# A change to a kernel

A Trainium2 kernel in Tile. Each change is traced through the code before it is run; then its result is given, and at the end why.

## The inputs

From the reference program:

~~~python
kernel_name = 'mk_recurrent_d1_jaxref_r4_78e0d2'
~~~

The reference program's inputs, by name, type and shape:

~~~text
L0_attn_x: float32 [8, 512, 512]
L0_attn_Wq: float32 [512, 512]
L0_attn_Wk: float32 [512, 512]
L0_attn_Wv: float32 [512, 512]
L0_attn_Wo: float32 [512, 512]
L0_attn_Wg1: float32 [512, 32]
L0_attn_Wg2: float32 [32, 512]
L0_attn_norm_weight: float32 [512]
L0_ffn_gate_w: float32 [16, 512]
L0_ffn_Wg: float32 [16, 512, 128]
L0_ffn_Wu: float32 [16, 512, 128]
L0_ffn_Wd: float32 [16, 128, 512]
L0_ffn_sWg: float32 [512, 128]
L0_ffn_sWu: float32 [512, 128]
L0_ffn_sWd: float32 [128, 512]
L0_ffn_shared_gate_w: float32 [512, 1]
~~~

## The kernel

This version passes the check below. Parts that the changes do not touch are left out, as marked.

~~~python
from contextlib import ExitStack
import numpy as np
import concourse.bass as bass
import concourse.tile as tile
from concourse import mybir
from concourse._compat import with_exitstack
F32 = mybir.dt.float32
F32R = mybir.dt.float32r
F16 = mybir.dt.float16
BF16 = mybir.dt.bfloat16
I32 = mybir.dt.int32
U32 = mybir.dt.uint32
AF = mybir.ActivationFunctionType
ALU = mybir.AluOpType
AX = mybir.AxisListType
P = 128
B, N, D = 8, 512, 512
T = B * N
NT = T // P
H, HD = 16, 32
G, HG = 4, 4
C = 128
NC = N // C
KC = D // P
E, F, TOPK = 16, 128, 4
DW = D + E
RK = HD
LN_EPS, RMS_EPS = 1e-5, 1e-6
# ... lines 29 to 43 stand in the diff
    c = {}
    lam = -(f(2.0) ** (f(-8.0) * (np.arange(H, dtype=f) + f(1.0)) / f(H))).astype(f)
    i = np.arange(C, dtype=f)
    diff = i[None, :] - i[:, None]
    dec = np.exp(lam[None, :, None] * np.maximum(diff, f(0.0))[:, None, :])
    c["dmask"] = np.where(diff[:, None, :] >= 0, dec, f(0.0))
    dq = np.exp(lam[:, None] * (i[None, :] + f(1.0)))
    c["dq"] = np.repeat(dq.reshape(G, HG, 1, C), HD, axis=2).reshape(G, P, C).transpose(1, 0, 2)
    c["dk"] = np.exp(lam[None, :] * (f(C) - f(1.0) - i[:, None]))
    lc = np.exp(lam * f(C))
    c["lamc"] = np.repeat(lc.reshape(G, HG, 1), HD, axis=2).reshape(G, P).T
    half = HD // 2
    theta = (f(BASE) ** (f(-2.0) * np.arange(half, dtype=f) / f(HD))).astype(f)
    ang = (np.arange(N, dtype=f)[None, :] * theta[:, None]).astype(f)
    c["cos"] = np.tile(np.cos(ang), (2 * HG, 1))
    c["sin"] = np.tile(np.concatenate([-np.sin(ang), np.sin(ang)], axis=0), (HG, 1))
    c["blk"] = np.kron(np.eye(HG), np.ones((HD, HD)))
    c["ident"] = np.eye(P)
    sel = np.zeros((P, G, 2, H))
    exp = np.zeros((NC, 2, H, G, P))
    for g in range(G):
# ... lines 65 to 78 left out
    c["count"] = np.tile(np.arange(NB)[None, :], (P, 1))
    return {k: np.ascontiguousarray(v.reshape(P, -1), dtype=f) for k, v in c.items()}
@with_exitstack
def tile_block(ctx: ExitStack, tc: tile.TileContext, a: dict, out: bass.AP):
    nc = tc.nc
    PSUM, DRAM = bass.MemoryType.PSUM, bass.MemoryType.DRAM
    x = a["x"]
    def pool(stack, name, bufs=1, **kw):
# ... lines 87 to 89 left out
    const = pool(ctx, "const")
    dram = pool(ctx, "dram", space=DRAM)
    xn_d = dram.tile([T, DW], F32, name="xn_d")
    sum_d = [dram.tile([T + P, D], F32, name=f"sum{u}_d") for u in range(2)]
    sig_d = dram.tile([B, P, G, N], F32, name="sig_d")
    on_d = dram.tile([B, P, G, N], F32, name="on_d")
# ... lines 96 to 101 left out
    def split(src, hi, lo, engine=None):
        high = nc.scalar.copy(hi, src)
        (engine or nc.vector).tensor_tensor(lo, src, raw(hi), ALU.subtract)
        return high
    latest = []
    def matmul3(ps, pairs, first=True, last=True):
        terms = [t for (sh, sl), (mh, ml) in pairs for t in ((sh, mh), (sh, ml), (sl, mh))]
        for n, (s, m) in enumerate(terms):
            latest[:] = [nc.tensor.matmul(
                ps, lhsT=s, rhs=m, start=(first and n == 0),
                stop=(last and n == len(terms) - 1))]
    def bank(p, name, tag=None):
        return p.tile([P, 512], F32, tag=tag or p.name, name=name)
    at1 = pool(ctx, "at1")
    at2 = pool(ctx, "at2", bufs=2)
    atp = pool(ctx, "atp", space=PSUM, bufs=2)
    asp = pool(ctx, "asp", space=PSUM, bufs=2)
    pha = ExitStack()
    pas = pool(pha, "pas")
# ... lines 121 to 156 stand in the diff
    shg = pas.tile([P, NT], F32, tag="shg", name="shg")
    def transposed(src, k, hi, lo, name):
        ps = bank(pab, f"psT_{name}_{k}", "tr")
        for t in range(NC):
            nc.tensor.transpose(
# ... lines 162 to 207 stand in the diff
        g1 = pax.tile([3 * RK, N], F32R, tag="g1", name=f"g1_{b}", bufs=1)
        nc.scalar.copy(g1, pr[: 3 * RK])
        lo2 = slice(RK, 2 * RK)
        nc.vector.tensor_tensor(g1[lo2], pr[lo2], raw(g1)[lo2], ALU.subtract)
        hh = pax.tile([P, N], F32R, tag="hh", name=f"shh_{b}", bufs=1)
        hl = pax.tile([P, N], F32R, tag="hl", name=f"shl_{b}", bufs=1)
        h = pax.tile([P, N], F32, tag="s", name=f"ss_{b}", bufs=1)
        nc.scalar.activation(h, pg, AF.Silu)
        nc.vector.tensor_tensor(h, h, pu, ALU.mult)
        split(h, hh, hl)
        pl = bank(pab, f"pl_{b}", "tr")
# ... lines 219 to 230 left out
        yield
        for g in range(G):
            sig = pax.tile([P, N], F32, tag="sig", name=f"sig_{b}_{g}")
            pgt = bank(pab, f"pgt_{b}_{g}", "pr")
# ... lines 235 to 237 left out
            nc.sync.dma_start(sig_d[b, :, g, :], sig)
        yield
        for t in range(NC):
            y = pax.tile([P, D], F32, tag="y", name=f"ysh_{b}_{t}")
            ts = slice(t * P, (t + 1) * P)
            py = bank(pab, f"psy_{b}_{t}", "p" + "gu"[t % 2])
            matmul3(py, [((hh[:, ts], hl[:, ts]), (sh_h[:, 2, :], sh_l[:, 2, :]))])
            nc.scalar.activation(y, py, AF.Copy, scale=sg[:, t : t + 1])
            r0 = b * N + t * P
            nc.sync.dma_start(sum_d[0][r0 : r0 + P, :], y)
        if b:
# ... lines 249 to 265 stand in the diff
        nc.vector.tensor_copy(mif, mi[:, :, :TOPK].rearrange("p i k -> p k i"))
        oh = rp.tile([P, TOPK, E, NT], F32, tag="oh", name="oh")
        for k in range(TOPK):
            nc.vector.tensor_tensor(
                oh[:, k], mif[:, k].unsqueeze(1).to_broadcast([P, E, NT]),
                count[:, :E].unsqueeze(2).to_broadcast([P, E, NT]), ALU.is_equal)
        zero = rp.tile([P, E * NT], F32, tag="zero", name="zero")
        nc.vector.memset(zero, 0.0)
        chosen = rp.tile([P, E * NT], BF16, tag="chosen", name="chosen")
        c2 = rp.tile([P, 2, E * NT], F32, tag="c2", name="c2")
        ohf = oh.rearrange("p k e i -> p k (e i)")
        nc.vector.tensor_tensor(c2, ohf[:, :2], ohf[:, 2:], ALU.add)
        nc.vector.tensor_tensor(chosen, c2[:, 0], c2[:, 1], ALU.add)
# ... lines 279 to 282 left out
        pw, pt = bank(pab, "r_pw", "pr"), bank(pab, "r_pt", "pg")
        nc.tensor.matmul(pt, lhsT=ones_h, rhs=chosen, start=True, stop=True)
        nc.tensor.matmul(pw, lhsT=before_h, rhs=chosen, start=True, stop=True)
        run = rp.tile([P, E, NT], F32, tag="run", name="run")
        runf = run.rearrange("p e i -> p (e i)")
        nc.vector.tensor_tensor_scan(runf, pt, zero, 0.0, ALU.add, ALU.add)
        upto = run[:, :, NT - 1]
# ... lines 290 to 334 stand in the diff
        rows = rp.tile([P, TOPK, NT], F32, tag="rows", name="rows")
        nc.vector.tensor_reduce(
            rows, ohr.rearrange("p k (e i) -> p k i e", i=NT), axis=AX.X, op=ALU.add)
        slot = rp.tile([P, TOPK, NT], I32, tag="slot", name="slot")
        nc.vector.tensor_copy(slot, rows)
        def weights_and_tiles():
            v = mx[:, :, :TOPK]
            wk_t = rp.tile([P, TOPK, NT], F32, tag="wk_t", name="wk_t")
            wki = wk_t.rearrange("p k i -> p i k")
            nc.vector.tensor_tensor(
                wki, v, mx[:, :, 0:1].to_broadcast([P, NT, TOPK]), ALU.subtract)
            nc.scalar.activation(wk_t, wk_t, AF.Exp)
            den = rp.tile([P, NT], F32, tag="den", name="den")
            nc.vector.tensor_reduce(den, wki, axis=AX.X, op=ALU.add)
            nc.vector.reciprocal(den, den)
            nc.vector.tensor_tensor(
                wk_t, wk_t, den.unsqueeze(1).to_broadcast([P, TOPK, NT]), ALU.mult)
            comb = rp.tile([P, NT, E], F32, tag="comb", name="comb")
            wsel = rp.tile([P, TOPK, E, NT], F32, tag="ohr", name="wsel")
            for k in range(TOPK):
                nc.vector.tensor_tensor(
                    wsel[:, k], oh[:, k], wk_t[:, k].unsqueeze(1).to_broadcast([P, E, NT]), ALU.mult)
# ... lines 357 to 393 stand in the diff
        nc.vector.tensor_scalar(part[:, 1], slf, P - 1, None, ALU.bitwise_and)
        pf = rp.tile([P, 2, TOPK * NT], F32, tag="pf", name="pf")
        nc.vector.tensor_copy(pf, part)
        nc.vector.tensor_scalar(pf[:, 1], pf[:, 1], -1.0, 0.5, ALU.mult, ALU.add)
        cnt = rp.tile([P, NB], F16, tag="cnt", name="cnt")
        nc.vector.tensor_copy(cnt, count)
        ptok = bank(pab, "r_tok", "pu")
        factors = {}
        lag = 2
        for i in range(NT + lag):
            if i < NT:
                factors[i] = []
                for k in range(TOPK):
                    col = k * NT + i
                    oa = rp.tile([P, NB], F16, tag="oa", name=f"oa_{i}_{k}", bufs=12)
                    nc.vector.tensor_scalar(
                        oa, cnt, pf[:, 0, col : col + 1], token[:, i : i + 1],
                        ALU.is_equal, ALU.mult)
                    ob = rp.tile([P, P], F16, tag="ob", name=f"ob_{i}_{k}", bufs=12)
                    nc.scalar.activation(
                        ob, count[:, :P], AF.Sign, bias=pf[:, 1, col : col + 1], scale=1.0)
                    factors[i].append((ob, oa))
            if i >= lag:
                with tc.issue_after(latest[-1].ins):
                    for k, (ob, oa) in enumerate(factors.pop(i - lag)):
                        nc.tensor.matmul(
                            ptok[:, :NB], lhsT=ob, rhs=oa, start=(i == lag and k == 0),
                            stop=(i == NT + lag - 1 and k == TOPK - 1))
            yield
            if i == NT // 4:
                weights_and_tiles()
                yield
        tsum = rp.tile([P, NB], F32, tag="tsum", name="tsum")
        nc.vector.tensor_copy(tsum, ptok[:, :NB])
        ptd = bank(pab, "r_tokd", "pr")
        nc.tensor.matmul(ptd[:, :NB], lhsT=steps, rhs=tsum, start=True, stop=True)
        v = rp.tile([P, NB], F32, tag="v", name="v")
        nc.vector.tensor_copy(v, ptd[:, :NB])
        pos = rp.tile([P, NB], F32, tag="pos", name="pos")
        nc.vector.tensor_scalar(pos, v, 0.0, None, ALU.is_gt)
        none = rp.tile([P, NB], F32, tag="none", name="none")
        nc.vector.tensor_scalar(none, v, 0.0, spill, ALU.is_equal, ALU.mult)
        nc.vector.tensor_tensor(v, v, pos, ALU.subtract)
        nc.vector.tensor_scalar(tok, v, float(T // 2), None, ALU.add)
# ... lines 438 to 452 stand in the diff
                for k in range(KC):
                    nc.tensor.transpose(
                        ps[:, k * P : (k + 1) * P], xb[:, k * P : (k + 1) * P], ident)
                ts = slice(t * P, (t + 1) * P)
# ... lines 457 to 462 stand in the diff
            pp = bank(atp, f"p{n}_{b}_{g}")
            matmul3(pp, [((wh[:, k, gs], wl[:, k, gs]), xT[k]) for k in range(KC)])
            s = at2.tile([P, N], F32, tag="s", name=f"s{n}_{b}_{g}")
            nc.scalar.activation(s, pp, AF.Silu)
            sw = at2.tile([P, N], F32, tag="sw", name=f"sw{n}_{b}_{g}")
            nc.vector.stream_shuffle(sw, s, SWAP)
            r = at2.tile([P, N], F32, tag=f"{n}T", name=f"{n}T_{b}_{g}")
            nc.gpsimd.tensor_tensor(r, s, cos, ALU.mult)
            (nc.gpsimd if b in POOL else nc.vector).tensor_tensor(sw, sw, sin, ALU.mult)
            (nc.gpsimd if b in POOL else nc.vector).tensor_tensor(r, r, sw, ALU.add)
            return r
        kT = project("k", 0)
        yield
        qT = project("q", 0)
        yield
        v = at1.tile([P, NC, D], F32, tag="v", name=f"v_{b}")
        wvh, wvl = wqkv["wv"]
        for t in range(NC):
            ts = slice(t * P, (t + 1) * P)
            pv = bank(atp, f"pv_{b}_{t}")
            matmul3(pv, [((xT[k][0][:, ts], xT[k][1][:, ts]), (wvh[:, k], wvl[:, k]))
                         for k in range(KC)])
            nc.scalar.copy(v[:, t, :], pv)
            if t % 2:
                yield
        for g in range(G):
            gs = slice(g * P, (g + 1) * P)
            sc = []
            def scores(jj):
                pss = [asp.tile([P, NC, C], F32, tag="asp", name=f"ps_{b}_{g}_{jj + j}")
                       for j in range(2)]
                for c in range(NC):
                    cs = slice(c * C, (c + 1) * C)
                    for j in range(2):
                        hs = slice((jj + j) * HD, (jj + j + 1) * HD)
                        nc.tensor.matmul(
                            pss[j][:, c], lhsT=kT[hs, cs], rhs=qT[hs, cs], start=True, stop=True)
                for j in range(2):
                    h = g * HG + jj + j
                    s = at2.tile([P, NC, C], F32, tag="sc", name=f"sc_{b}_{h}", bufs=4)
# ... lines 503 to 535 left out
            st = at1.tile([P, NC - 1, P], F32, tag="st", name=f"st_{b}_{g}")
# ... lines 537 to 545 left out
            for c in range(NC):
                cs = slice(c * C, (c + 1) * C)
                if c:
                    nc.tensor.matmul(
                        po[:, cs], lhsT=st[:, c - 1], rhs=qd[:, c - 1], start=True, stop=False)
                for j in range(HG):
                    h = g * HG + j
                    nc.tensor.matmul(
                        po[j * HD : (j + 1) * HD, cs], lhsT=v[:, c, h * HD : (h + 1) * HD],
                        rhs=sc[j][:, c], start=(c == 0), stop=True)
            nc.vector.tensor_tensor(on[:, g, :], po, on[:, g, :], ALU.mult)
            yield
            if g + 1 < G:
                kT, qT = kT_next, qT_next
        pm = bank(atp, f"pm_{b}")
        for g in range(G):
            sq = at2.tile([P, N], F32, tag="s", name=f"sq_{b}_{g}")
            nc.scalar.activation(sq, on[:, g, :], AF.Square)
            for c in range(NC):
                nc.tensor.matmul(
                    pm[c * 32 : (c + 1) * 32, :C], lhsT=sel[:, g, :],
                    rhs=sq[:, c * C : (c + 1) * C], start=(g == 0), stop=(g == G - 1))
        rs = at1.tile([P, C], F32, tag="rs", name=f"rs_{b}")
        nc.scalar.activation(rs, pm[:, :C], AF.Sqrt, bias=eps_rms, scale=1.0)
        nc.vector.reciprocal(rs, rs)
# ... lines 571 to 591 stand in the diff
            if next(stages, stages) is stages:
                return
            n = None if n is None else n - 1
    def both(*parts):
        at = [0] * len(parts)
        total = sum(n for _, n in parts)
        for i in range(1, total + 1):
            for p, (stages, n) in enumerate(parts):
                while at[p] * total < n * i:
                    at[p] += 1
                    emit(stages, 1)
        for stages, _ in parts:
            emit(stages)
    def first(stages, n):
        for _ in range(n):
            yield next(stages)
# ... lines 608 to 620 stand in the diff
    dmask = load("dmask", [P, H, C])
    dq = load("dq", [P, G, C])
    sel = load("sel", [P, G, 2 * H])
    second = load("second", [P, 1])
    count = load("count", [P, NB], pas)
    token = load("token", [P, NT], pas)
    spill = load("spill", [P, 1], pas)
    before = load("before", [P, P], pas)
    steps = load("steps", [P, P], pas)
    exp_t = pax.tile([P, D], F32, tag="raw", name="exp_raw", bufs=3)
# ... lines 631 to 640 stand in the diff
    phx.close()
    both((routing(), 35), (first(others, N_ROUTING), N_ROUTING))
    pha.close()
    moe = ExitStack()
    mo2 = pool(moe, "mo2", bufs=2, reuse_waits="tile")
# ... lines 646 to 658 stand in the diff
                .rearrange("o p f -> (o p) f")))
        hi = mo2.tile(shape, F32R, tag=f"h{name}", name=f"h{name}_{j}")
        lo = mo2.tile(shape, F32R, tag=f"l{name}", name=f"l{name}_{j}")
        split(w, hi, lo)
        return hi, lo
    def blocks(j):
        return (2 * j, 2 * j + 1) if j < NPAIR else (NPAIR + j,)
    def expert_rows(j):
        cols = blocks(j)
        n = len(cols)
        xg = mo2.tile([P, n, DW], F32, tag="xg", name=f"xg_{j}", bufs=3)
        for u, col in enumerate(cols):
            nc.gpsimd.indirect_dma_start(
                out=xg[:, u, :], out_offset=None, in_=xn_d[:, :],
# ... lines 673 to 679 stand in the diff
    def expert_transposes(j, k):
        c = tiles[j]
        n = len(blocks(j))
        ps = bank(mop, f"pst_{j}_{k}", "mm")
        for kk in range(4 // n):
            for u in range(n):
                c0 = (kk * n + u) * P
                nc.tensor.transpose(
                    ps[:, c0 : c0 + P], c["xg"][:, u, (k + kk) * P : (k + kk + 1) * P], ident)
        hi = mo2.tile([P, 4 // n, n * P], F32R, tag=f"xh{k}", name=f"xh_{j}_{k}")
        lo = mo2.tile([P, 4 // n, n * P], F32R, tag=f"xl{k}", name=f"xl_{j}_{k}")
        split(ps.rearrange("p (k t) -> p k t", t=n * P), hi, lo)
        c["xT"] += [(hi[:, kk], lo[:, kk]) for kk in range(4 // n)]
    def swiglu(c, j, ps_g, ps_u, width):
        h = mo2.tile([P, width], F32, tag="h", name=f"h_{j}", bufs=1)
        nc.scalar.activation(h, ps_g, AF.Silu)
        nc.vector.tensor_tensor(h, h, ps_u, ALU.mult)
        return h
    def split_h(c, j, h, width):
        hh = mo2.tile([P, width], F32R, tag="hh", name=f"hh_{j}")
        hl = mo2.tile([P, width], F32R, tag="hl", name=f"hl_{j}")
        split(h, hh, hl)
        c["hs"] = hh, hl
    def pair_in(j, n):
# ... lines 704 to 708 left out
        pg, pu = (c["pgu"][:, u * TS : (u + 1) * TS] for u in range(2))
# ... lines 710 to 714 left out
    def single_in(j):
# ... lines 716 to 719 left out
        matmul3(pgu[:, : 2 * F].rearrange("p (n f) -> p n f", f=F),
                [(c["xT"][k], (wh[:, :, k * F : (k + 1) * F], wl[:, :, k * F : (k + 1) * F]))
                 for k in range(KC)])
        c["h"] = swiglu(c, j, pgu[:, :F], pgu[:, F : 2 * F], F)
    def single_turn(j):
        c = tiles[j]
        ps = bank(mop, f"psh_{j}", "mm")
        nc.tensor.transpose(ps[:, :P], c["h"], ident)
        split_h(c, j, ps[:, :P], P)
    def expert_out(j, u):
        c = tiles[j]
        (wh, wl), (hh, hl) = c["d"], c["hs"]
        us = slice(u * P, (u + 1) * P)
        py = mop.tile([P, 512], F32, tag="mm", name=f"py_{j}_{u}")
        matmul3(py, [((hh[:, us], hl[:, us]), (wh[:, 0, :], wl[:, 0, :]))])
        y = mo2.tile([P, D], F32, tag="y", name=f"y_{j}_{u}")
        nc.scalar.activation(y, py, AF.Copy, scale=c["wr"][:, u : u + 1])
        col = blocks(j)[u]
        nc.gpsimd.indirect_dma_start(
            out=sum_d[col % 2][:, :],
# ... lines 740 to 752 stand in the diff
                yield
            elif NPAIR <= j < NU:
                single_in(j)
                yield
            if i < NPAIR:
                expert_transposes(i, 2)
                yield
# ... lines 760 to 767 stand in the diff
    both((first(others, N_PAIRS), N_PAIRS), (first(units, 6 * NPAIR), 6 * NPAIR))
    both((first(others, N_SINGLES), N_SINGLES), (units, 3 * (NU - NPAIR)))
    moe.close()
    tl1 = pool(ctx, "tl1", reuse_waits="tile")
    tl2 = pool(ctx, "tl2", bufs=2, reuse_waits="tile")
    tlp = pool(ctx, "tlp", space=PSUM, bufs=4, reuse_waits="tile")
    nw = load("nw", [P, G], tl1)
    wo_h = tl1.tile([P, KC, D], F32R, tag="wo_h", name="wo_h")
    wo_l = tl1.tile([P, KC, D], F32R, tag="wo_l", name="wo_l")
    for k in range(KC):
        wo_r = tl2.tile([P, D], F32, tag="wo_r", name=f"wo_r_{k}")
        nc.sync.dma_start(wo_r, a["wo"][k * P : (k + 1) * P, :])
        nc.vector.tensor_scalar(wo_r, wo_r, nw[:, k : k + 1], None, ALU.mult)
# ... lines 781 to 794 stand in the diff
        yield
        for t in range(NC):
            i = b * NC + t
            ts = slice(t * P, (t + 1) * P)
            acc = tl2.tile([P, D], F32, tag="acc", name=f"acc_{b}_{t}", bufs=6)
            r0 = b * N + t * P
            nc.sync.dma_start(acc, sum_d[0][r0 : r0 + P, :])
            nc.gpsimd.dma_start(acc, sum_d[1][r0 : r0 + P, :], accum_op=ALU.add)
            xo = tl2.tile([P, D], F32, tag="xo", name=f"xo_{i}")
            nc.sync.dma_start(xo, x[b, ts, :])
            with tc.issue_after(high.ins):
                nc.scalar.activation(acc, acc, AF.Silu)
            pw = bank(tlp, f"pw_{i}")
            matmul3(pw, [((oh[g][:, ts], ol[g][:, ts]), (wo_h[:, g], wo_l[:, g]))
                         for g in range(G)])
            nc.vector.tensor_tensor(acc, acc, pw, ALU.mult)
            nc.vector.tensor_tensor(acc, acc, xo, ALU.add)
# ... lines 812 to 820 stand in the diff
    L0_ffn_sWd, L0_ffn_shared_gate_w,
):
    import concourse.bacc as bacc
    from concourse.bass_utils import run_bass_kernel_spmd
    def arr(v):
        return np.asarray(v)
    def by_rows(w):
        w = arr(w)
        lead = w.shape[:-2]
        w = w.reshape(*lead, KC, P, w.shape[-1])
        return np.moveaxis(w, -3, -2).reshape(*lead, P, -1)
    experts = np.concatenate([by_rows(L0_ffn_Wg), by_rows(L0_ffn_Wu), arr(L0_ffn_Wd)], axis=2)
    shared = np.concatenate([by_rows(L0_ffn_sWg), by_rows(L0_ffn_sWu), arr(L0_ffn_sWd)], axis=1)
    g1 = arr(L0_attn_Wg1)
    rtg = np.concatenate(
        [g1, g1, g1, arr(L0_ffn_gate_w).T, arr(L0_ffn_shared_gate_w),
         np.zeros((D, P - LG0 - NL), g1.dtype)], axis=1)
    given = {
        "x": arr(L0_attn_x), "wq": arr(L0_attn_Wq), "wk": arr(L0_attn_Wk), "wv": arr(L0_attn_Wv),
        "wo": arr(L0_attn_Wo), "wg2": np.concatenate([arr(L0_attn_Wg2)] * 3, axis=0),
# ... lines 841 to 855 left out
~~~

## The check

Each version is built for the chip and then run in the instruction-level simulator with its race detector on. The run must end, and the outputs must be finite and agree with the reference within bounds. A version can fail by a data race, a semaphore race, a deadlock, NaN or inf, wrong values, a read of memory that it has not written, or a refusal by the build. The simulator fills memory that was never written with NaN and refuses most reads of bytes that still belong to an earlier tile. Tile gives a tile its slot at its first write; tiles of one tag take their slots in the order in which the code first writes them, while other ready work may be reordered; a deadlock over slots is found when the kernel is built.

## Change 1, to the kernel above

~~~diff
--- before.py
+++ after.py
@@ -29,15 +29,18 @@
 BASE = 10000.0
 NB = (T * TOPK + E * (P - 1)) // P
 NB += NB % 2
+NQUAD = (T * TOPK // P - 3 * E) // 4
 NPAIR = (T * TOPK // P - E) // 2
 NU = NPAIR + NB - 2 * NPAIR
+NW = NU - NQUAD
+SIZES = (4, 2, 1)
 TS = 2 * P
 LG0 = 96
 NL = E + 1
 POOL = (2,)
 SHARED, BEFORE, MIDDLE, LAST = (0, 1, 2), (0, 1, 2, 3), (4, 5), (6, 7)
 N_ROUTING, N_PAIRS, N_SINGLES, N_LEAD = 28, 37, 40, 14
-N_ATT = 5 + NC // 2 + 5 * G - 2
+N_ATT = 4 + NC // 2 + 5 * G - 2
 SWAP = [(i + HD // 2) % HD for i in range(HD)]
 def shape_constants():
     f = np.float32
@@ -121,36 +124,55 @@
     pab = pool(pha, "pab", space=PSUM, bufs=1)
     phx = ExitStack()
     pax = pool(phx, "pax", bufs=2)
-    xs = {}
+    raws, xs, latest_norm = {}, {}, []
+    mhalf = const.tile([P, NC], F32, tag="mhalf", name="mhalf")
+    nc.vector.memset(mhalf, -0.5)
+    eps_rms = const.tile([P, 1], F32, tag="eps_rms", name="eps_rms")
+    nc.vector.memset(eps_rms, RMS_EPS)
     def load_x(b):
         t = pax.tile([P, NC, D], F32, tag="x", name=f"x_{b}")
         for n in range(NC):
             nc.sync.dma_start(t[:, n], x[b, n * P : (n + 1) * P, :])
-        xs[b] = t
+        return t
+    def norm(b):
+        xb = raws.pop(b) if b in raws else load_x(b)
+        mv = pax.tile([P, NC, 2], F32, tag="mv", name=f"mv_{b}")
+        for t in range(NC):
+            st = pax.tile([P, 6], F32, tag="st", name=f"st_{b}_{t}")
+            nc.vector.bn_stats(st, xb[:, t, :])
+            nc.vector.bn_aggr(mv[:, t, :], st)
+        rstd = pax.tile([P, NC], F32, tag="rstd", name=f"rstd_{b}")
+        nc.vector.tensor_scalar(rstd, mv[:, :, 1], LN_EPS, None, ALU.add)
+        nc.gpsimd.tensor_tensor(rstd, rstd, mhalf, ALU.pow)
+        for t in range(NC):
+            latest_norm[:] = [nc.vector.tensor_scalar(
+                xb[:, t, :], xb[:, t, :], mv[:, t, 0:1], rstd[:, t : t + 1],
+                ALU.subtract, ALU.mult)]
+        nc.sync.dma_start(
+            xn_d[b * N : (b + 1) * N, :D].rearrange("(t p) d -> p t d", p=P), xb)
+        return xb
     def load_split(src, hi, lo, name, engine=None):
         t = pax.tile([P, D], F32, tag="raw", name=f"{name}_raw", bufs=3)
         nc.sync.dma_start(t, src)
         split(t, hi, lo, engine)
     ident = load("ident", [P, P])
-    load_x(0)
+    raws[0] = load_x(0)
     rtg_h = pas.tile([P, KC, P], F32R, tag="rtg_h", name="rtg_h")
     rtg_l = pas.tile([P, KC, P], F32R, tag="rtg_l", name="rtg_l")
     load_split(a["rtg"], rtg_h.rearrange("p k c -> p (k c)"),
                rtg_l.rearrange("p k c -> p (k c)"), "rtg")
     sh_h = pas.tile([P, 3, 512], F32R, tag="sh_h", name="sh_h")
     sh_l = pas.tile([P, 3, 512], F32R, tag="sh_l", name="sh_l")
-    for n in range(3):
-        load_split(a["shared"][:, n * 512 : (n + 1) * 512], sh_h[:, n], sh_l[:, n], f"shr{n}")
+    xs[0] = norm(0)
+    with tc.issue_after(latest_norm[0].ins):
+        for n in range(3):
+            load_split(a["shared"][:, n * 512 : (n + 1) * 512], sh_h[:, n], sh_l[:, n], f"shr{n}")
     wg2 = pax.tile([P, D], F32, tag="raw", name="wg2_raw", bufs=3)
     nc.sync.dma_start(wg2[: 3 * RK], a["wg2"])
     wg2_s = pas.tile([3 * RK, D], F32R, tag="wg2_s", name="wg2_s")
     nc.scalar.copy(wg2_s, wg2[: 3 * RK])
     lo3 = slice(2 * RK, 3 * RK)
     nc.vector.tensor_tensor(wg2_s[lo3], wg2[lo3], raw(wg2_s)[lo3], ALU.subtract)
-    mhalf = const.tile([P, NC], F32, tag="mhalf", name="mhalf")
-    nc.vector.memset(mhalf, -0.5)
-    eps_rms = const.tile([P, 1], F32, tag="eps_rms", name="eps_rms")
-    nc.vector.memset(eps_rms, RMS_EPS)
     lg = pas.tile([P, NT, NL], F32, tag="lg", name="lg")
     mx = pas.tile([P, NT, 8], F32, tag="mx", name="mx")
     mi = pas.tile([P, NT, 8], U32, tag="mi", name="mi")
@@ -162,46 +184,35 @@
                 ps[:, t * P : (t + 1) * P], src[:, t, k * P : (k + 1) * P], ident)
         split(ps, hi, lo)
     shared_xT = {}
-    nc.sync.dma_start(sum_d[0][T:, :], a["zero"])
     def clear(i0, i1):
         nc.sync.dma_start(
             sum_d[1][i0 * P : i1 * P, :].rearrange("(i p) d -> p i d", p=P),
             a["zero"].unsqueeze(1).to_broadcast([P, i1 - i0, D]))
     def phase_a(b):
-        if b not in xs:
-            load_x(b)
-        xb = xs.pop(b)
-        mv = pax.tile([P, NC, 2], F32, tag="mv", name=f"mv_{b}")
-        for t in range(NC):
-            st = pax.tile([P, 6], F32, tag="st", name=f"st_{b}_{t}")
-            nc.vector.bn_stats(st, xb[:, t, :])
-            nc.vector.bn_aggr(mv[:, t, :], st)
-        rstd = pax.tile([P, NC], F32, tag="rstd", name=f"rstd_{b}")
-        nc.vector.tensor_scalar(rstd, mv[:, :, 1], LN_EPS, None, ALU.add)
-        nc.gpsimd.tensor_tensor(rstd, rstd, mhalf, ALU.pow)
-        for t in range(NC):
-            nc.vector.tensor_scalar(
-                xb[:, t, :], xb[:, t, :], mv[:, t, 0:1], rstd[:, t : t + 1],
-                ALU.subtract, ALU.mult)
-        nc.sync.dma_start(
-            xn_d[b * N : (b + 1) * N, :D].rearrange("(t p) d -> p t d", p=P), xb)
+        xb = xs.pop(b) if b in xs else norm(b)
         def w(n, k):
             s = slice(k * F, (k + 1) * F)
             return sh_h[:, n, s], sh_l[:, n, s]
         pr, pg, pu = (bank(pab, f"p{n}_{b}", f"p{n}") for n in "rgu")
         if b in SHARED:
             xTh, xTl = (at1.tile([P, KC, N], F32R, tag=f"xT{n}", name=f"xT{n}_{b}") for n in "hl")
+        xT = []
+        def turn(k):
+            if b in SHARED:
+                xT.append((xTh[:, k], xTl[:, k]))
+            else:
+                xT.append([pax.tile([P, N], F32R, tag=f"xT{n}", name=f"xT{n}_a{b}_{k}")
+                           for n in "hl"])
+            transposed(xb, k, *xT[k], f"a{b}")
+        turn(0)
         for k in range(KC):
-            if b in SHARED:
-                hi, lo = xTh[:, k], xTl[:, k]
-                shared_xT.setdefault(b, []).append((hi, lo))
-            else:
-                hi, lo = (pax.tile([P, N], F32R, tag=f"xT{n}", name=f"xT{n}_a{b}_{k}")
-                          for n in "hl")
-            transposed(xb, k, hi, lo, f"a{b}")
-            xT = hi, lo
-            for ps, wt in ((pr, (rtg_h[:, k, :], rtg_l[:, k, :])), (pg, w(0, k)), (pu, w(1, k))):
-                matmul3(ps, [(wt, xT)], k == 0, k == KC - 1)
+            matmul3(pr, [((rtg_h[:, k, :], rtg_l[:, k, :]), xT[k])], k == 0, k == KC - 1)
+            if k + 1 < KC:
+                turn(k + 1)
+            for n, ps in enumerate((pg, pu)):
+                matmul3(ps, [(w(n, k), xT[k])], k == 0, k == KC - 1)
+        if b in SHARED:
+            shared_xT[b] = xT
         yield
         lgT = pax.tile([P, N], F32, tag="lgT", name=f"lgT_{b}", bufs=1)
         nc.scalar.copy(lgT[LG0 : LG0 + NL], pr[LG0 : LG0 + NL])
@@ -249,17 +260,17 @@
             clear((b - 1) * (NT + 1) // (B - 1), b * (NT + 1) // (B - 1))
         yield
     wqkv = {}
-    def load_w(name):
+    def load_w(name, engine=nc.gpsimd):
         hi = const.tile([P, KC, D], F32R, tag=f"{name}_h", name=f"{name}_h")
         lo = const.tile([P, KC, D], F32R, tag=f"{name}_l", name=f"{name}_l")
         for k in range(KC):
             load_split(a[name][k * P : (k + 1) * P, :], hi[:, k], lo[:, k], f"{name}{k}",
-                       nc.gpsimd)
+                       engine)
         wqkv[name] = hi, lo
     tok = const.tile([P, NB], I32, tag="tok", name="tok")
     dest = const.tile([P, NB], I32, tag="dest", name="dest")
-    tex = const.tile([1, NU], I32, tag="tex", name="tex")
-    texoh = const.tile([P, NU, E], BF16, tag="texoh", name="texoh")
+    tex = const.tile([1, NW], I32, tag="tex", name="tex")
+    texoh = const.tile([P, NW, E], BF16, tag="texoh", name="texoh")
     def routing():
         rp = pool(pha, "rp", reuse_waits="tile")
         mif = rp.tile([P, TOPK, NT], F32, tag="mif", name="mif")
@@ -290,45 +301,50 @@
         n_e = rp.tile([P, E], F32, tag="n_e", name="n_e")
         nc.vector.tensor_copy(n_e, upto)
         nc.vector.tensor_tensor(n_e[:, 1:], upto[:, 1:], upto[:, : E - 1], ALU.subtract)
-        m_i = rp.tile([P, 3, E], I32, tag="m_i", name="m_i")
-        nc.vector.tensor_scalar(m_i[:, 2], n_e, float(P - 1), None, ALU.add)
-        nc.vector.tensor_scalar(m_i[:, 2], m_i[:, 2], 7, None, ALU.arith_shift_right)
-        nc.vector.tensor_scalar(m_i[:, 0], m_i[:, 2], 1, None, ALU.arith_shift_right)
-        nc.vector.tensor_scalar(m_i[:, 1], m_i[:, 2], 1, None, ALU.bitwise_and)
-        m = rp.tile([P, 2, E], F32, tag="m", name="m")
-        nc.vector.tensor_copy(m, m_i[:, :2])
-        pairs, single = m[:, 0], m[:, 1]
-        sums = rp.tile([P, 2, E], F32, tag="sums", name="sums")
+        m_i = rp.tile([P, 4, E], I32, tag="m_i", name="m_i")
+        nc.vector.tensor_scalar(m_i[:, 3], n_e, float(P - 1), None, ALU.add)
+        nc.vector.tensor_scalar(m_i[:, 3], m_i[:, 3], 7, None, ALU.arith_shift_right)
+        nc.vector.tensor_scalar(m_i[:, 2], m_i[:, 3], 1, None, ALU.bitwise_and)
+        nc.vector.tensor_scalar(
+            m_i[:, 1], m_i[:, 3], 1, 1, ALU.arith_shift_right, ALU.bitwise_and)
+        nc.vector.tensor_scalar(m_i[:, 0], m_i[:, 3], 2, None, ALU.arith_shift_right)
+        m = rp.tile([P, 3, E], F32, tag="m", name="m")
+        nc.vector.tensor_copy(m, m_i[:, :3])
         for n in range(2):
-            nc.vector.tensor_tensor_scan(
-                sums[:, n], m[:, n], zero[:, :E], 0.0, ALU.add, ALU.add)
-        pairs_to, singles_to = sums[:, 0], sums[:, 1]
-        jump = rp.tile([P, E], F32, tag="jump", name="jump")
-        nc.vector.tensor_tensor(jump, singles_to, single, ALU.subtract)
-        tmp = rp.tile([P, E], F32, tag="tmp", name="tmp")
-        nc.vector.tensor_tensor(
-            tmp, pairs_to[:, E - 1 : E].to_broadcast([P, E]), pairs_to, ALU.subtract)
-        nc.vector.scalar_tensor_tensor(jump, tmp, 2.0, jump, ALU.mult, ALU.add)
+            nc.vector.tensor_scalar(m[:, n], m[:, n], float(SIZES[n]), None, ALU.mult)
+        ends = rp.tile([P, 3, E], F32, tag="ends", name="ends")
+        nc.vector.tensor_tensor_scan(
+            ends.rearrange("p n e -> p (n e)"), m.rearrange("p n e -> p (n e)"),
+            zero[:, : 3 * E], 0.0, ALU.add, ALU.add)
+        begins = rp.tile([P, 3, E], F32, tag="begins", name="begins")
+        nc.vector.tensor_tensor(begins, ends, m, ALU.subtract)
+        jump = rp.tile([P, 2, E], F32, tag="jump", name="jump")
+        nc.vector.tensor_tensor(jump, begins[:, 1:], ends[:, :2], ALU.subtract)
         nc.vector.tensor_scalar(jump, jump, float(P), None, ALU.mult)
         off = rp.tile([P, E], F32, tag="off", name="off")
-        nc.vector.tensor_tensor(off, pairs_to, pairs, ALU.subtract)
-        nc.vector.scalar_tensor_tensor(off, off, float(TS), upto, ALU.mult, ALU.subtract)
+        nc.vector.scalar_tensor_tensor(off, begins[:, 0], float(P), upto, ALU.mult, ALU.subtract)
         nc.vector.tensor_tensor(off, off, n_e, ALU.add)
-        turn = rp.tile([P, E], F32, tag="turn", name="turn")
-        nc.vector.tensor_tensor(turn, upto, n_e, ALU.subtract)
-        nc.vector.scalar_tensor_tensor(turn, pairs, float(TS), turn, ALU.mult, ALU.add)
+        turn = rp.tile([P, 2, E], F32, tag="turn", name="turn")
+        nc.vector.tensor_tensor(turn[:, 0], upto, n_e, ALU.subtract)
+        nc.vector.scalar_tensor_tensor(
+            turn[:, 0], m[:, 0], float(P), turn[:, 0], ALU.mult, ALU.add)
+        nc.vector.scalar_tensor_tensor(
+            turn[:, 1], m[:, 1], float(P), turn[:, 0], ALU.mult, ALU.add)
         row = rp.tile([P, E, NT], F32, tag="row", name="row")
         rowf = row.rearrange("p e i -> p (e i)")
         nc.vector.tensor_tensor(rowf, runf, pt, ALU.subtract)
         nc.vector.tensor_tensor(rowf, rowf, pw, ALU.add)
-        late = rp.tile([P, E, NT], F32, tag="c2", name="late")
-        nc.vector.tensor_tensor(
-            late, row, turn.unsqueeze(2).to_broadcast([P, E, NT]), ALU.is_ge)
-        nc.vector.tensor_tensor(
-            late, late, jump.unsqueeze(2).to_broadcast([P, E, NT]), ALU.mult)
+        late = rp.tile([P, 2, E, NT], F32, tag="c2", name="late")
+        for n in range(2):
+            nc.vector.tensor_tensor(
+                late[:, n], row, turn[:, n].unsqueeze(2).to_broadcast([P, E, NT]), ALU.is_ge)
+            nc.vector.tensor_tensor(
+                late[:, n], late[:, n], jump[:, n].unsqueeze(2).to_broadcast([P, E, NT]),
+                ALU.mult)
         nc.vector.tensor_tensor(
             row, row, off.unsqueeze(2).to_broadcast([P, E, NT]), ALU.add)
-        nc.vector.tensor_tensor(row, row, late, ALU.add)
+        for n in range(2):
+            nc.vector.tensor_tensor(row, row, late[:, n], ALU.add)
         ohr = rp.tile([P, TOPK, E * NT], F32, tag="ohr", name="ohr")
         for k in range(TOPK):
             nc.vector.tensor_tensor(ohr[:, k], ohf[:, k], rowf, ALU.mult)
@@ -357,37 +373,29 @@
             nc.vector.tensor_reduce(
                 comb, wsel.rearrange("p k e i -> p i e k"), axis=AX.X, op=ALU.add)
             nc.sync.dma_start(xn_d[:, D:].rearrange("(i p) e -> p i e", p=P), comb)
-            nsing = NU - NPAIR
-            texf = rp.tile([P, NU], F32, tag="texf", name="texf")
-            le = rp.tile([P, NB // 2, E], F32, tag="ohr", name="le")
-            half = rp.tile([P, NB // 2], F32, tag="half", name="half")
-            nc.vector.tensor_tensor(
-                le, pairs_to.unsqueeze(1).to_broadcast([P, NB // 2, E]),
-                count[:, : NB // 2].unsqueeze(2).to_broadcast([P, NB // 2, E]), ALU.is_le)
-            nc.vector.tensor_reduce(half, le, axis=AX.X, op=ALU.add)
-            nc.vector.tensor_copy(texf[:, :NPAIR], half[:, :NPAIR])
-            tail_e = texf[:, NPAIR:].rearrange("p (i u) -> p i u", u=2)
-            nc.vector.tensor_copy(
-                tail_e, half[:, NPAIR:].unsqueeze(2).to_broadcast([P, nsing // 2, 2]))
-            order = rp.tile([P, nsing], F32, tag="order", name="order")
-            nc.vector.scalar_tensor_tensor(
-                order, pairs_to[:, E - 1 : E].to_broadcast([P, nsing]), -2.0,
-                count[:, 2 * NPAIR : NB], ALU.mult, ALU.add)
-            le2 = rp.tile([P, nsing, E], F32, tag="ohr", name="le2")
-            nc.vector.tensor_tensor(
-                le2, singles_to.unsqueeze(1).to_broadcast([P, nsing, E]),
-                order.unsqueeze(2).to_broadcast([P, nsing, E]), ALU.is_le)
-            ends = rp.tile([P, nsing], F32, tag="ends", name="ends")
-            nc.vector.tensor_reduce(ends, le2, axis=AX.X, op=ALU.add)
-            back = rp.tile([P, nsing], F32, tag="back", name="back")
-            nc.vector.tensor_scalar(back, order, 0.0, float(-E), ALU.is_ge, ALU.mult)
-            nc.vector.tensor_tensor(ends, ends, back, ALU.add)
-            nc.vector.tensor_tensor(texf[:, NPAIR:], texf[:, NPAIR:], ends, ALU.add)
+            texf = rp.tile([P, NW], F32, tag="texf", name="texf")
+            w0, b0 = 0, 0
+            for n, size in enumerate(SIZES):
+                b1 = (4 * NQUAD, 2 * NPAIR, NB)[n]
+                w1 = w0 + (b1 - b0) // size
+                nw, ne = w1 - w0, (n + 1) * E
+                block = count[:, b0:b1].rearrange("p (w s) -> p w s", s=size)[:, :, 0]
+                le = rp.tile([P, nw, ne], F32, tag="ohr", name=f"le{n}")
+                nc.vector.tensor_tensor(
+                    le, ends[:, : n + 1].rearrange("p n e -> p (n e)").unsqueeze(1)
+                    .to_broadcast([P, nw, ne]), block.unsqueeze(2).to_broadcast([P, nw, ne]),
+                    ALU.is_le)
+                nc.vector.tensor_reduce(texf[:, w0:w1], le, axis=AX.X, op=ALU.add)
+                for i in range(n):
+                    nc.vector.scalar_tensor_tensor(
+                        texf[:, w0:w1], le[:, :, (i + 1) * E - 1], float(-E), texf[:, w0:w1],
+                        ALU.mult, ALU.add)
+                w0, b0 = w1, b1
             nc.vector.tensor_scalar(texf, texf, float(E - 1), None, ALU.min)
             nc.vector.tensor_copy(tex, texf[0:1])
             nc.vector.tensor_tensor(
-                texoh, texf.unsqueeze(2).to_broadcast([P, NU, E]),
-                count[:, :E].unsqueeze(1).to_broadcast([P, NU, E]), ALU.is_equal)
+                texoh, texf.unsqueeze(2).to_broadcast([P, NW, E]),
+                count[:, :E].unsqueeze(1).to_broadcast([P, NW, E]), ALU.is_equal)
         part = rp.tile([P, 2, TOPK * NT], I32, tag="part", name="part")
         slf = slot.rearrange("p k i -> p (k i)")
         nc.vector.tensor_scalar(part[:, 0], slf, 7, None, ALU.arith_shift_right)
@@ -438,15 +446,14 @@
         nc.vector.tensor_tensor(v, v, none, ALU.add)
         nc.vector.tensor_scalar(dest, v, float(T // 2), None, ALU.add)
     normed = {}
+    finish = []
     def attention(b):
-        on = at1.tile([P, G, N], F32, tag="on", name=f"on_{b}")
-        nc.sync.dma_start(on, sig_d[b])
         if b in SHARED:
             xT = shared_xT.pop(b)
         else:
             xh, xl = (at1.tile([P, KC, N], F32R, tag=f"xT{n}", name=f"xT{n}_{b}") for n in "hl")
             for t in range(NC):
-                xb = at2.tile([P, D], F32, tag="xb", name=f"xb_{b}_{t}")
+                xb = at2.tile([P, D], F32, tag="sc", name=f"xb_{b}_{t}", bufs=4)
                 r0 = b * N + t * P
                 nc.sync.dma_start(xb, xn_d[r0 : r0 + P, :D])
                 ps = bank(atp, f"psT_b{b}_{t}")
@@ -457,6 +464,10 @@
                 split(ps.rearrange("p (k t) -> p k t", t=P), xh[:, :, ts], xl[:, :, ts])
             xT = [(xh[:, k], xl[:, k]) for k in range(KC)]
         yield
+        if finish:
+            finish.pop()()
+        on = at1.tile([P, G, N], F32, tag="on", name=f"on_{b}")
+        nc.sync.dma_start(on, sig_d[b])
         def project(n, g):
             wh, wl = wqkv["w" + n]
             gs = slice(g * P, (g + 1) * P)
@@ -571,21 +582,22 @@
         rh = at1.tile([P, C], F32R, tag="rh", name=f"rh_{b}")
         nc.vector.tensor_copy(rh, rs)
         nc.vector.scalar_tensor_tensor(rh, raw(rh), second, rs, ALU.mult, ALU.subtract)
-        yield
-        for c in range(NC):
-            cs = slice(c * C, (c + 1) * C)
-            rows = slice(c * 32, (c + 1) * 32)
-            pb = bank(atp, f"pb_{b}_{c}")
-            for g in range(G):
-                nc.tensor.matmul(
-                    pb[:, g * P : (g + 1) * P], lhsT=exp_r[rows, g, :], rhs=rh[rows, :],
-                    start=True, stop=True)
-            nc.vector.tensor_tensor(
-                on[:, :, cs], on[:, :, cs], pb.rearrange("p (g t) -> p g t", t=C), ALU.mult)
-        if b == B - 1:
-            normed[b] = on
-        else:
-            nc.sync.dma_start(on_d[b], on)
+        def end():
+            for c in range(NC):
+                cs = slice(c * C, (c + 1) * C)
+                rows = slice(c * 32, (c + 1) * 32)
+                pb = bank(atp, f"pb_{b}_{c}")
+                for g in range(G):
+                    nc.tensor.matmul(
+                        pb[:, g * P : (g + 1) * P], lhsT=exp_r[rows, g, :], rhs=rh[rows, :],
+                        start=True, stop=True)
+                nc.vector.tensor_tensor(
+                    on[:, :, cs], on[:, :, cs], pb.rearrange("p (g t) -> p g t", t=C), ALU.mult)
+            if b == B - 1:
+                normed[b] = on
+            else:
+                nc.sync.dma_start(on_d[b], on)
+        finish.append(end)
         yield
     def emit(stages, n=None):
         while n is None or n > 0:
@@ -608,13 +620,18 @@
     def chain(*parts):
         for p in parts:
             yield from p
-    emit(phase_a(0))
-    load_w("wv")
-    load_x(4)
-    load_w("wk")
-    load_w("wq")
+    a0, a1 = attention(0), attention(1)
+    start = phase_a(0)
+    emit(start, 1)
+    load_w("wk", nc.vector)
     cos = load("cos", [P, N])
     sin = load("sin", [P, N])
+    emit(start, 1)
+    emit(a0, 2)
+    raws[4] = load_x(4)
+    load_w("wq")
+    load_w("wv")
+    nc.sync.dma_start(sum_d[0][T:, :], a["zero"])
     dk = load("dk", [P, H])
     blk = load("blk", [P, P])
     lamc = load("lamc", [P, G])
@@ -631,10 +648,9 @@
     nc.sync.dma_start(exp_t, a["exp"])
     exp_r = const.tile([P, G, P], F32R, tag="exp_r", name="exp_r")
     nc.vector.tensor_copy(exp_r.rearrange("p g q -> p (g q)"), exp_t)
-    load_x(5)
-    a0, a1 = attention(0), attention(1)
+    raws[5] = load_x(5)
     others = chain(*(attention(b) for b in range(2, B)))
-    both((chain(phase_a(4), phase_a(5)), 8), (a0, 18))
+    both((chain(start, phase_a(4), phase_a(5)), 10), (a0, 16))
     both((chain(phase_a(1), phase_a(6)), 8), (a0, N_ATT))
     both((chain(phase_a(7), phase_a(3)), 8), (a1, 18))
     both((phase_a(2), 4), (a1, N_ATT))
@@ -646,13 +662,17 @@
     mop = pool(moe, "mop", space=PSUM, bufs=3, reuse_waits="tile")
     weights = []
     tiles = {}
+    def load_of(j):
+        return j // 2 if j < 2 * NQUAD else j - NQUAD
     def expert_weights(j, name, n0, n1):
+        if j and load_of(j) == load_of(j - 1):
+            return tiles[j - 1][name]
         shape = [P, n1 - n0, 512]
         w = mo2.tile(shape, F32, tag=f"w{name}", name=f"w{name}_{j}", bufs=n1 - n0)
         with ExitStack() as behind:
             if weights:
                 behind.enter_context(tc.issue_after(weights[-1].ins))
-            e = nc.sync.value_load(tex[0:1, j : j + 1], min_val=0, max_val=E - 1)
+            e = nc.sync.value_load(tex[0:1, load_of(j) : load_of(j) + 1], min_val=0, max_val=E - 1)
             weights.append(nc.sync.dma_start(
                 w.rearrange("p a b -> p (a b)"),
                 a["experts"][bass.ds(e, 1), :, n0 * 512 : n1 * 512]
@@ -673,7 +693,7 @@
                 in_offset=bass.IndirectOffsetOnAxis(ap=tok[:, col : col + 1], axis=0))
         we = mo2.tile([P, n, E], F32, tag="we", name=f"we_{j}")
         nc.vector.tensor_tensor(
-            we, xg[:, :, D:], texoh[:, j].unsqueeze(1).to_broadcast([P, n, E]), ALU.mult)
+            we, xg[:, :, D:], texoh[:, load_of(j)].unsqueeze(1).to_broadcast([P, n, E]), ALU.mult)
         wr = mo2.tile([P, n], F32, tag="wr", name=f"wr_{j}", bufs=4)
         nc.vector.tensor_reduce(wr, we, axis=AX.X, op=ALU.add)
         tiles[j] = {"xg": xg, "wr": wr, "gu": expert_weights(j, "gu", 0, 2), "xT": []}
@@ -740,13 +760,16 @@
             out_offset=bass.IndirectOffsetOnAxis(ap=dest[:, col : col + 1], axis=0),
             in_=y[:, :], in_offset=None, compute_op=ALU.add)
     def expert_units():
-        for i in range(NU + 2):
+        for i in range(NU + 3):
             j, jj = i - 1, i - 2
             if i < NU:
                 expert_rows(i)
                 expert_transposes(i, 0)
                 yield
-            if NPAIR <= jj:
+            if NPAIR <= jj - 1:
+                expert_out(jj - 1, 0)
+                yield
+            if NPAIR <= jj < NU:
                 single_turn(jj)
             if 0 <= j < NPAIR:
                 pair_in(j, 0)
@@ -760,8 +783,8 @@
             if 0 <= j < NPAIR:
                 pair_in(j, 1)
                 yield
-            if 0 <= jj:
-                for u in range(len(blocks(jj))):
+            if 0 <= jj < NPAIR:
+                for u in range(2):
                     expert_out(jj, u)
                     yield
     units = expert_units()
@@ -781,14 +804,16 @@
         split(wo_r, wo_h[:, k], wo_l[:, k])
     def tail(b):
         oh, ol = [], []
+        if b == B - 1:
+            last = [at1.tile([P, G, N], F32R, tag=f"xT{n}", name=f"o{n}_{b}") for n in "hl"]
         for g in range(G):
             if b == B - 1:
-                o = normed[b][:, g]
+                o, hi, lo = normed[b][:, g], last[0][:, g], last[1][:, g]
             else:
                 o = tl2.tile([P, N], F32, tag="o", name=f"o_{b}_{g}")
                 nc.sync.dma_start(o, on_d[b, :, g, :])
-            hi = tl1.tile([P, N], F32R, tag=f"oh{g}", name=f"oh_{b}_{g}")
-            lo = tl1.tile([P, N], F32R, tag=f"ol{g}", name=f"ol_{b}_{g}")
+                hi = tl1.tile([P, N], F32R, tag=f"oh{g}", name=f"oh_{b}_{g}")
+                lo = tl1.tile([P, N], F32R, tag=f"ol{g}", name=f"ol_{b}_{g}")
             high = split(o, hi, lo)
             oh.append(hi)
             ol.append(lo)
@@ -812,9 +837,17 @@
             nc.sync.dma_start(out[b, ts, :], acc)
             yield
     emit(others, N_LEAD)
+    tails = chain(*(tail(b) for b in range(B - 1)))
+    n = (NC + 1) * (B - 1) - NC
     both((others, N_ATT * (B - 2) - N_ROUTING - N_PAIRS - N_SINGLES - N_LEAD),
-         (chain(*(tail(b) for b in range(B - 1))), (NC + 1) * (B - 1)))
-    emit(tail(B - 1))
+         (first(tails, n), n))
+    emit(tails, 1)
+    finish.pop()()
+    emit(tails, 1)
+    final = tail(B - 1)
+    emit(final, 1)
+    emit(tails)
+    emit(final)
 def kernel(
     L0_attn_x, L0_attn_Wq, L0_attn_Wk, L0_attn_Wv, L0_attn_Wo, L0_attn_Wg1, L0_attn_Wg2,
     L0_attn_norm_weight, L0_ffn_gate_w, L0_ffn_Wg, L0_ffn_Wu, L0_ffn_Wd, L0_ffn_sWg, L0_ffn_sWu,
~~~

### Trace

1. The hunks in order.
- Constants: NQUAD, NW and SIZES are new; N_ATT drops by one.
- Phase A setup: `load_x` returns its tile; `norm(b)` is split out; `mhalf` and `eps_rms` move earlier; the shared-weight split is issued behind the norm (tags x, mv, st, rstd, raw).
- `phase_a`: transposes run one k ahead (PSUM tags tr, pr, pg, pu).
- `load_w` takes an engine; `tex` and `texoh` shrink to NW.
- Routing: three block sizes (m_i, m, ends, begins, jump, turn, late, ohr).
- `attention`: the load of `on` moves after the first yield, xb uses tag "sc", and the last part becomes `end()`, stored in `finish`.
- Driver: `start`, `a0` and the loads are reordered.
- Experts: weights are shared through `load_of`; outputs of singles come one trip later.
- Tail: the last batch puts its split in tags xTh/xTl of `at1`, and `finish` runs between tails.

2. Constants. T*TOPK/P = 128. NB = 18416//128 = 143, made 144. NQUAD = (128-48)//4 = 20, NPAIR = 56, NU = 88, NW = 68. Loads are 20 quads, (112-80)/2 = 16 pairs and 32 singles, 68 in all. `load_of` gives 0 for j=0 and 1, 19 for j=39, 20 for 40, 35 for 55, 36 for 56, 67 for 87. The table sizes agree.

3. Are the first 80 blocks always whole quads? Each expert loses at most 3 blocks to rounding down by 4, so at least 80 of 128 blocks lie in quads. By the same count 112 lie in quads or pairs. The fixed split holds.

4. Routing arithmetic. `ends` is one running sum over 48 entries, `zero[:, : 3 * E]` lies within 512 columns, and `begins` = ends - m. A row r of an expert goes to begins0*128 + r. Past m0*128 it gains (begins1-ends0)*128, so it lands at begins1*128 + (r - m0*128). Past m1 more it gains the second jump. `turn` matches both limits, because m is already in blocks. `late` takes exactly the bytes of c2, 2*512 floats.

5. Expert lookup. For n=2, `le` is [P, 32, 48], 6144 bytes in the 8192 of "ohr". The loop subtracts 16 where entry 15 is set and 16 where entry 31 is set, which leaves the index in the group that holds the block. n=0 has w 0..19, n=1 has 20..35, n=2 has 36..67. Correct for the first, a middle and the last trip. The shift and the mask stay on int32.

6. Expert pipeline. At trip i, `expert_out(i-3)` for singles comes before `single_turn(i-2)`. wr has 4 slots and holds i-3 to i; wr(i) takes the slot of i-4, last read at trip i-1. hh/hl of i-3 are read before those of i-1 come. Yields are 88+56+56+56+112+32+32 = 432, so 336 then 96 match the driver. A shared gu tile is read by units 2q and 2q+1, and its slot is needed again only at unit 2q+4. The lines that make "d" are left out, so its first write cannot be read here.

7. Phase A. `norm(0)` uses `mhalf` after its memset. In `phase_a`, `turn(k+1)` fills xT before trip k+1 uses it, and `shared_xT[b]` is set before the first yield. Pools and tags are as before.

8. The driver's beginning. The lines are `start = phase_a(0)`, `emit(start, 1)`, `load_w("wk", nc.vector)`, cos, sin, `emit(start, 1)`, `emit(a0, 2)`. `emit` calls `next` n times. The question is whether all that `a0` reads in its first two stages is written by then.

9. Stages of `phase_a(0)`. Stage 1 ends after the projections. Stage 2 runs from `lgT` through `pl` to the `yield` just before `for g in range(G):`. Stage 3 holds `nc.sync.dma_start(sig_d[b, :, g, :], sig)` and stage 4 the shared output. Could the left-out lines shift this? `both((phase_a(2), 4), ...)` and the new total of 10 for `chain(start, phase_a(4), phase_a(5))`, that is 2+4+4, fit four stages. The printed yield stands before the sig loop in any case, so two `next` calls reach that yield at most. No sig has been emitted.

10. Stages of `attention(0)`. Batch 0 is in SHARED, so the first `next` pops `shared_xT[0]` and stops at the first yield. The second `next` skips the empty `finish`, then runs `on = at1.tile(...)` and `nc.sync.dma_start(on, sig_d[b])`, then `kT = project("k", 0)`. The weights wk, cos and sin are there. But `sig_d[0]` is read here, in the code's order, ahead of stage 3 of `start`.

11. Does anything write `sig_d[0]` earlier? The only printed writer is in stage 3 of `phase_a`, and it runs for batch 0 only when `both((chain(start, phase_a(4), phase_a(5)), 10), (a0, 16))` resumes `start`. Tile derives dependences from the order of accesses, so the later write is made to wait for this read, not the reverse. No reordering of ready work can repair that: the read precedes the first write of the whole tile `sig_d`. The simulator has NaN in those bytes, and `on` would enter `nc.vector.tensor_tensor(on[:, g, :], po, on[:, g, :], ALU.mult)`.

12. In the old code `a0` was started only after `emit(phase_a(0))` had run all four stages, so the read followed the write. Batch 1 and later still do: `a1` starts after `phase_a(1)` has finished.

13. The rest, briefly. xb in tag "sc" has shape [P, 512], the bytes of the score tile, with the same bufs=4. `finish` is popped by the next attention after its first yield and before its `on` takes the single slot, so slot order holds. In the tail `normed[B-1]` is set by `finish.pop()()` before `tail(B - 1)` begins, and last[0], last[1] take the freed xT slots of `at1`.

14. Weighing. The single fault is step 10, certain on every schedule: the DMA into `on` for batch 0 takes `sig_d[0]`, which nothing has written. The first complaint should be a read of unwritten memory. Less likely forms of the same fault are a refusal or a stall while building, or NaN seen further on.

Verdict before the run: it reads memory that it has not written, or goes out of bounds (chance of passing: 4 in 100).

### Result

The version produced NaN or inf.

~~~text
NonfiniteError: sig_d_63 has 262144 nan elements, 100%
~~~

## Trying a fix

Step 10 found this fault. The NaN tensor `sig_d_63` is the DRAM tile `sig_d`; 262144 elements is P*G*N = 128*4*512, one whole batch, so `sig_d[0]` is wholly unwritten. Loading `on` one stage later follows stage 3 of `start` and keeps the early key projection.

~~~diff
--- before.py
+++ after.py
@@ -467,6 +467,4 @@
         if finish:
             finish.pop()()
-        on = at1.tile([P, G, N], F32, tag="on", name=f"on_{b}")
-        nc.sync.dma_start(on, sig_d[b])
         def project(n, g):
             wh, wl = wqkv["w" + n]
@@ -485,4 +483,6 @@
         kT = project("k", 0)
         yield
+        on = at1.tile([P, G, N], F32, tag="on", name=f"on_{b}")
+        nc.sync.dma_start(on, sig_d[b])
         qT = project("q", 0)
         yield
~~~

The first trip of `both` resumes `start` before `a0`, so all four sig stores of batch 0 precede the load of `on`. `finish.pop()()` still comes before the next `on` takes the single slot, and stage counts and space stay the same. The first multiply into `on` is far later. The remaining risk is a second fault in the expert pipeline or the tail, which the NaN stop may have hidden. Chance of passing: 85 in 100.

The patched version passed the check.

The pass confirms that loading `on` one stage later removes the NaN; no second fault showed. The patch cures the fault and keeps the early key projection. It gives up issuing that load ahead of the projection, for later batches too, although batch 0 alone was read too early. The first trip of `both` does resume `start` before `a0`. No other printed place needs mending. The patched version was not run on a chip.

## Why change 1 failed

Tile takes dependences from the order in which the code makes the accesses, so a read issued ahead of a tile's first write has no writer to wait for. Before the change `emit(phase_a(0))` ran whole before `a0` was created, which protected the load of `on`. A chip would be harmed too (not run): `on` would take whatever HBM held and multiply it into batch 0's attention.

The trace in hindsight. The cause was reached rightly: step 10, after counting stages in step 9, decided it, and step 11 gave why no reordering repairs it. One part of step 14 is false: "The first complaint should be a read of unwritten memory", with NaN among the "Less likely forms". The message is a NonfiniteError on the `sig_d` elements themselves. These counts of steps 2 to 6 hold: 143 made 144, NU 88, NW 68, 432 yields, 6144 of 8192 bytes. One clause of step 6 is false as a general statement: "its slot is needed again only at unit 2q+4" fails for the last quad, q = 19, because load 21 takes that slot at unit 41, which is 2q+3; this does no harm, since unit 39 reads its weights at trip 40. The runs bear out step 9's reading of the stages of `phase_a`, which left-out lines had kept open. Step 6 left the "d" tiles open; the patched version passed with those lines as they are.

To carry over. When generator stages of producer and consumer are interleaved anew, count the `next` calls on each and check that every read of a tile, in DRAM or on the chip, is emitted in code order after the writes of the bytes that it reads; a write to another part of the same tile does not help.
